# A change to a kernel

A Trainium2 kernel in raw Bass. Each change is traced through the code before it is run; then its result is given, and at the end why.

## The inputs

The reference program's inputs, by name, type and shape:

~~~text
x: float32 [1250, 512]
src: int32 [21250]
dst: int32 [21250]
edge_weight: float32 [21250]
L0_gnn_weight: float32 [512, 512]
L0_gnn_bias: float32 [512]
L0_mix_W_in: float32 [512, 512]
L0_mix_b_in: float32 [512]
L0_mix_Wq: float32 [64, 32]
L0_mix_Wk: float32 [64, 32]
L0_mix_Wv: float32 [64, 64]
L0_mix_W_out: float32 [512, 512]
L0_mix_b_out: float32 [512]
L0_ffn_attn_w: float32 [512, 1]
L0_ffn_attn_b: float32 [1]
L0_ffn_gate_w: float32 [512, 8]
L0_ffn_gate_b: float32 [8]
L0_ffn_w1: float32 [8, 512, 256]
L0_ffn_b1: float32 [8, 256]
L0_ffn_w2: float32 [8, 256, 512]
L0_ffn_b2: float32 [8, 512]
~~~

## The kernel

This version passes the check below. Parts that the changes do not touch are left out, as marked.

~~~python
from contextlib import ExitStack
import numpy as np
import concourse.bass as bass
from concourse import mybir
ALU = mybir.AluOpType
ACT = mybir.ActivationFunctionType
AX = mybir.AxisListType
F32, F16, BF16 = mybir.dt.float32, mybir.dt.float16, mybir.dt.bfloat16
I32, U32 = mybir.dt.int32, mybir.dt.uint32
P = 128
EPS = 1e-5
FAR = -1e30
def build(nc, x, src, dst, edge_weight, gnn_w, gnn_b, w_in, b_in, wq, wk, wv, w_out, b_out,
          attn_w, attn_b, gate_w, gate_b, w1, b1, w2, b2, out):
    N, D = x.shape
    NE = src.shape[0]
    HD, SL = wq.shape
    NH = D // HD
    NX, _, H = w1.shape
    T = (N + P - 1) // P
    NP = T * P
    TAIL = N - (T - 1) * P
    C = D // P
    HC = H // P
    RB = 16
    SEG = P // RB
    SPAN = NP // SEG
    BY_SPAN = (1 << 21) // SPAN + 1
    NB = NP // RB
    WIN = 3
    WE = WIN * P
    NT = NB * WIN
    GB = 512 // SPAN
    NG = (NB + GB - 1) // GB
    EP = 125
    EC = NE // EP
    LOW = 8
    BH = NB // LOW
# ... lines 39 to 41 left out
    Q = 4
    RING = 3
    SLOTS = [2, 1, 1] * T + [3, 3, 4, 4, 3, 3]
    assert sum(SLOTS) * Q == NT
    adj = nc.dram_tensor("adjacency", (NP, NP), F32).ap()
    adj_blocks = adj.rearrange("(b r) (h l) -> b (r h) l", r=RB, h=SEG)
    ctx = ExitStack()
    with ctx:
        def sb(name, shape, dt=F32):
            return ctx.enter_context(nc.sbuf_tensor(name, shape, dt))
        def sem(name):
            return ctx.enter_context(nc.semaphore(name))
        bank = [ctx.enter_context(nc.psum_tensor(f"bank{i}", [P, 512], F32)) for i in range(8)]
        ident = sb("ident", [P, P])
        ones = sb("ones", [P, P])
        iota_i = sb("iota_i", [P, SPAN], I32)
# ... lines 58 to 68 left out
        xn = sb("xn", [P, T, D])
        support = sb("support", [P, T, D])
        w_in_sb = sb("w_in_sb", [P, C, D])
        w_vo = sb("w_vo", [P, C, D])
# ... lines 73 to 105 left out
        q_t = sb("q_t", [P, 2, NP])
        k_max_t = sb("k_max_t", [P, 2])
        k_inv = sb("k_inv", [P, 2])
        mid_t = sb("mid_t", [P, C, P])
        def carve(space, at, rows, dims, dt=F32):
            n = int(np.prod(dims))
            words = n if dt in (F32, I32) else (n + 1) // 2
            flat = space[0:rows, at:at + words]
            if dt is not F32:
                flat = flat.bitcast(dt)
            names = [f"d{i}" for i in range(len(dims))]
            view = flat[:, 0:n].rearrange(f"p ({' '.join(names)}) -> p {' '.join(names)}",
                                          **dict(zip(names[1:], dims[1:]))) if len(dims) > 1 else flat
            return view, at + words
        adj_space = sb("adj_space", [P, T * NP])
        AT = adj_space[:].rearrange("p (t n) -> p t n", t=T)
        at = 0
        w_gnn, at = carve(adj_space, at, P, [C, D])
        w_out_sb, at = carve(adj_space, at, P, [C, D])
        w_in_t, at = carve(adj_space, at, P, [C, D])
        w_qk, at = carve(adj_space, at, P, [C, D])
        hot_hi, at = carve(adj_space, at, EP, [EC, BH], BF16)
        below_lo, at = carve(adj_space, at, EP, [EC, LOW + 1], BF16)
        dst_w, at = carve(adj_space, at, NB, [WE], I32)
        src_w, at = carve(adj_space, at, NB, [WE], I32)
        t_i, at = carve(adj_space, at, NB, [4, WE], I32)
        key_w, at = carve(adj_space, at, NB, [WE])
        assert at <= T * NP
        x2_space = sb("x2_space", [P, C * NP])
        x2_t = x2_space[:].rearrange("p (c n) -> p c n", c=C)
        k_sb, at = carve(x2_space, 0, P, [T, D // 2])
        b_out_b = x2_space[:, at:at + D]
        kxn, at = carve(x2_space, at, P, [2, D])
        kxn_t, at = carve(x2_space, at, P, [C, 2, P])
        place_w, at = carve(x2_space, at, NB, [WE])
        assert at <= C * NP
        hot_space = sb("hot_space", [P, (RING * (3 * P + SPAN) + 2 * P) * Q // 2])
        hot_row, at = carve(hot_space, 0, P, [RING, 3, P, Q], BF16)
        hot_col, at = carve(hot_space, at, P, [RING, SPAN, Q], BF16)
        hot_key, at = carve(hot_space, at, P, [2, P, Q], BF16)
        wgt_r = stage[:].rearrange("p a b n -> p (a b n)")[:, 0:NT]
        junk, at = carve(hot_space, 0, P, [D])
        pool_acc, at = carve(hot_space, at, P, [D])
        pool_add, at = carve(hot_space, at, P, [2, D])
        x_t_space = sb("x_t_space", [P, 2 * C * P])
        x_t, _ = carve(x_t_space, 0, P, [2, C, P])
        k_diag, at = carve(x_t_space, 0, P, [2, P])
        k_max, at = carve(x_t_space, at, P, [D // 2])
        z_sb, _ = carve(x_t_space, 0, P, [2, D])
        s = {}
        def S(name):
            if name not in s:
                s[name] = sem(name)
            return s[name]
        XT, SUP, QK, QT = [[(k, t) for t in range(T)] for k in ("x_t", "support", "qk", "q_t")]
        uses = [
            ["count", "edges"] + [("adj", g) for g in range(0, NG, 2)]
            + [("expert", i) for i in range(0, 2 * T, 4)],
            ["start", "weights"] + ["covered"] + [("adj", g) for g in range(1, NG, 2)]
            + [("expert", i) for i in range(1, 2 * T, 4)],
            ["two_vt", ("w_in_t", 0), ("w_in_t", 2), "b_qk_row"] + XT + ["k_max_t"]
            + [("x2_t", m) for m in range(0, T, 2)] + ["score_max"] + [("expert", i) for i in range(2, 2 * T, 4)],
            [("w_in_t", 1), ("w_in_t", 3), "b_qk"] + QT + ["k_max_b"]
            + [("x2_t", m) for m in range(1, T, 2)] + ["score_b"] + [("expert", i) for i in range(3, 2 * T, 4)],
            [("w_vo", 0), ("w_qk", 0)] + SUP[0::2] + [("kxn", 0), "mid_t"] + [("out", m) for m in range(0, T, 4)]
            + ["pooled"] + [("hid", i) for i in range(0, 12, 4)],
            [("w_vo", 1), ("w_qk", 1)] + SUP[1::2] + [("kxn", 1), ("z", 0)] + [("out", m) for m in range(1, T, 4)]
            + ["gates"] + [("hid", i) for i in range(1, 12, 4)],
            [("w_vo", 2), ("w_qk", 2)] + QK[0::2] + ["k_sum", ("kxn_t", 0), ("z", 1)]
            + [("out", m) for m in range(2, T, 4)] + ["gates_b"] + [("hid", i) for i in range(2, 12, 4)],
            [("w_vo", 3), ("w_qk", 3)] + QK[1::2] + [("kxn_t", 1)] + [("out", m) for m in range(3, T, 4)]
            + [("hid", i) for i in range(3, 12, 4)],
        ]
        turn = {use: (b, n) for b, keys in enumerate(uses) for n, use in enumerate(keys)}
        filled = [sem(f"filled{b}") for b in range(8)]
        drained = [sem(f"drained{b}") for b in range(8)]
        def pt(use):
            return bank[turn[use][0]]
        def wait_free(eng, use):
            b, n = turn[use]
            if n:
                eng.wait_ge(drained[b], n)
        def wait_filled(eng, use):
            b, n = turn[use]
            eng.wait_ge(filled[b], n + 1)
        def wait_drained(eng, use):
            b, n = turn[use]
            eng.wait_ge(drained[b], n + 1)
        def groups_ended(before, after):
            ends = [min((g + 1) * GB, NB) * WIN for g in range(NG)]
            return [g for g in range(NG) if before < ends[g] <= after]
        def slot_tiles(k):
            return Q * sum(SLOTS[:k]), Q * sum(SLOTS[:k + 1])
# ... lines 199 to 202 left out
        tiny = sb("tiny", [P, 64])
        gw_sb = sb("gw_sb", [P, C, NX])
        gb_row = sb("gb_row", [1, NX])
        pooled = sb("pooled", [P, C])
        gate_b2 = sb("gate_b2", [P, 2])
        neg = sb("neg", [P, 2 * T + 1])
        fade = sb("fade", [P, T, 2])
        pool_sum = sb("pool_sum", [P, 1])
        pool_share = sb("pool_share", [P, 1])
        hid = AT[:, 0:4, :]
        e_w1 = AT[:, 4:6, 0:C * H].rearrange("p e (c h) -> p e c h", c=C)
        e_w2 = AT[:, 6:8, 0:HC * D].rearrange("p e (c n) -> p e c n", c=HC)
        e_b2 = AT[:, 8, 0:2 * D].rearrange("p (e n) -> p e n", e=2)
        e_b1 = tiny[:, 32:32 + 2 * HC].rearrange("p (e c) -> p e c", e=2)
        pre = support[:, 0:4, :]
        post = support[:, 4:8, :]
        rep_iota = stage[:, 0, 0, 0:P]
        rep_row = stage[:, 0, 1, 0:P]
        rep_col = stage[:, 0, 2, :]
        rep_acc = stage[:, 1, 0, :]
        rep_key, at = carve(hot_space, 0, EP, [EC])
        rep_place, at = carve(hot_space, at, EP, [EC])
        block = ctx.enter_context(nc.Block())
        @block.sync
        def _(sp):
            as_list = lambda a: a.rearrange("(p c) -> p c", p=EP)
            sp.dma_start(dst_all[:], as_list(dst)).then_inc(S("dst_in"), 16)
            sp.wait_ge(S("x_pad"), 1)
            third = T // 3
            for i in range(3):
                sp.dma_start(x_sb[:, third * i:third * (i + 1), :],
                             x[P * third * i:P * third * (i + 1), :].rearrange("(t p) d -> p t d", p=P)
                             ).then_inc(S(f"x_in{i}"), 16)
            sp.dma_start(x_sb[0:TAIL, T - 1, :], x[P * (T - 1):N, :]).then_inc(S("x_tail"), 16)
            sp.dma_start(w_gnn[:], gnn_w.rearrange("(c p) n -> p c n", p=P)).then_inc(S("w_gnn_in"), 16)
            sp.dma_start(src_all[:], as_list(src)).then_inc(S("list_in"), 16)
            sp.dma_start(w_all[:], as_list(edge_weight)).then_inc(S("list_in"), 16)
            sp.dma_start(b_sum[:], gnn_b.partition_broadcast(P)).then_inc(S("b_sum_in"), 16)
            sp.dma_start(b_out_b, b_out.partition_broadcast(P)).then_inc(S("b_sum_in"), 16)
            sp.dma_start(aw_b[:], attn_w.rearrange("d o -> (d o)").partition_broadcast(P)).then_inc(S("gate_in"), 16)
            sp.dma_start(ab_b[:], attn_b.partition_broadcast(P)).then_inc(S("gate_in"), 16)
            sp.dma_start(gw_sb[:], gate_w.rearrange("(c p) e -> p c e", p=P)).then_inc(S("gate_in"), 16)
            sp.dma_start(gb_row[:], gate_b.rearrange("(o e) -> o e", o=1)).then_inc(S("gate_in"), 16)
            for g in range(NG):
                nb = min(GB, NB - g * GB)
                wait_drained(sp, ("adj", g))
                sp.dma_start(adj_blocks[g * GB:g * GB + nb].rearrange("b q l -> q b l"),
                             stage[:, g % 2, 0:nb, :]).then_inc(S(f"adj_out{g % 2}"), 16)
            for half in range(2):
                sp.wait_ge(S(f"adj_out{half}"), 16 * ((NG + 1 - half) // 2))
            sp.wait_ge(S("missing_known"), 1)
            missing = sp.value_load(missing_i[0:1, 0:1], min_val=-NE, max_val=NE)
            with sp.If(missing != 0):
                with sp.Fori(0, NB) as b:
                    sp.wait_ge(S("block_summed"), b + 1)
                    sp.dma_start(adj_blocks[bass.ds(b, 1)].rearrange("b q l -> q (b l)"),
                                 rep_acc[:]).then_inc(S("block_out"), 16)
                sp.wait_ge(S("block_out"), 16 * NB)
            with sp.Else():
                sp.nop()
            for k in range(T):
                sp.dma_start(AT[:, k, :], adj[P * k:P * (k + 1), :]).then_inc(S(f"adj_in{k}"), 16)
            sp.wait_ge(S("chosen"), 1)
            wait_filled(sp, ("out", T - 1))
            for e in range(2):
                ex = sp.value_load(g_idx[0:1, e:e + 1], min_val=0, max_val=NX - 1)
                sp.dma_start(e_w1[:, e], w1[bass.ds(ex, 1)].rearrange("e (c p) h -> p (e c) h", p=P)
                             ).then_inc(S(f"w1_in{e}"), 16)
                sp.dma_start(e_b1[:, e, :], b1[bass.ds(ex, 1)].rearrange("e (p c) -> p (e c)", p=P)
                             ).then_inc(S(f"b1_in{e}"), 16)
                sp.dma_start(e_w2[:, e], w2[bass.ds(ex, 1)].rearrange("e (p c) h -> p (e c) h", p=P)
                             ).then_inc(S(f"w2_in{e}"), 16)
                sp.dma_start(e_b2[:, e, :], b2[bass.ds(ex, 1)].rearrange("e n -> (e n)").partition_broadcast(P)
                             ).then_inc(S(f"b2_in{e}"), 16)
            for m in range(T):
                rows = P if m < T - 1 else TAIL
                sp.wait_ge(S("y_ready"), m + 1)
                sp.dma_start(out[P * m:P * m + rows, :], x_sb[0:rows, m, :]).then_inc(S("y_out"), 16)
            sp.wait_ge(S("y_out"), 16 * T)
        @block.gpsimd
        def _(pool):
            pool.memset(x_sb[:, T - 1, :], 0.0).then_inc(S("x_pad"), 1)
            pool.iota(iota_i[:], [[1, SPAN]], base=0, channel_multiplier=0).then_inc(S("iota_i"), 1)
            pool.iota(part_i[:], [[0, 1]], base=0, channel_multiplier=1).then_inc(S("iota_i"), 1)
            pool.memset(two_qk[:], 0.0).then_inc(S("two_zero"), 1)
            pool.memset(two_v[:], 0.0).then_inc(S("two_zero"), 1)
            pool.memset(ident[:], 0.0).then_inc(S("const0"), 1)
            pool.memset(is_high[:], 0.0).then_inc(S("const0"), 1)
            pool.memset(above_high[:], 1.0).then_inc(S("const0"), 1)
            pool.memset(tail_far[:], 0.0).then_inc(S("const0"), 1)
            pool.wait_ge(S("const0"), 4)
            pool.affine_select(out=ident[:], in_=ident[:], compare_op=ALU.not_equal, fill=1.0, base=0,
                               pattern=[[-1, P]], channel_multiplier=1).then_inc(S("ident"), 1)
            pool.affine_select(out=is_high[:], in_=is_high[:], compare_op=ALU.not_equal, fill=1.0, base=0,
                               pattern=[[1, BH], [0, LOW]], channel_multiplier=-1).then_inc(S("digits"), 1)
            pool.affine_select(out=above_high[:], in_=above_high[:], compare_op=ALU.is_gt, fill=0.0, base=0,
                               pattern=[[1, BH], [0, LOW]], channel_multiplier=-1).then_inc(S("digits"), 1)
            pool.affine_select(out=tail_far[:], in_=tail_far[:], compare_op=ALU.is_ge, fill=FAR, base=TAIL - 1,
                               pattern=[[0, 1]], channel_multiplier=-1).then_inc(S("const"), 1)
            pool.memset(ones[:], 1.0).then_inc(S("const"), 1)
            pool.memset(mid_t[:], 0.0).then_inc(S("const"), 1)
            pool.wait_ge(S("starts"), 1)
            for dst_sb, table in ((dst_w, dst), (src_w, src), (wgt_w, edge_weight)):
                pool.indirect_dma_start(out=dst_sb[:], out_offset=None, in_=table.rearrange("(e o) -> e o", o=1),
                                        in_offset=bass.IndirectOffsetOnAxis(ap=start_u[:], axis=0)
                                        ).then_inc(S("window_in"), 16)
            pool.wait_ge(S("b_sum_in"), 32)
            pool.tensor_tensor(b_sum[:], b_sum[:], b_out_b, ALU.add).then_inc(S("b_sum"), 1)
            pool.wait_ge(S("b_sum"), 1)
            pool.wait_ge(S("normed"), T)
            for t in range(T):
                pool.tensor_tensor(x_sb[:, t, :], x_sb[:, t, :], b_sum[:], ALU.add).then_inc(S("x_biased"), 1)
        @block.tensor
        def _(pe):
            mm = nc.tensor.matmul
            def end(ins, use):
                ins.then_inc(filled[turn[use][0]], 1)
# ... lines 320 to 394 left out
            def turn_q(t):
                wait_free(pe, ("q_t", t))
                pe.wait_ge(S("q_ready"), t + 1)
                for h in range(2):
                    last = nc.tensor.transpose(pt(("q_t", t))[:, P * h:P * h + P],
                                               q_buf[:, t % 4, P * h:P * h + P], ident[:])
                end(last, ("q_t", t))
# ... lines 402 to 472 left out
                        last = nc.tensor.transpose(pt(("kxn_t", i))[:, (2 * j + h) * P:(2 * j + h + 1) * P],
                                                   kxn[:, h, P * c:P * c + P], ident[:])
# ... lines 475 to 490 left out
            def turn_x2(m):
                wait_free(pe, ("x2_t", m))
                pe.wait_ge(S("normed2"), m + 1)
                for c in range(C):
                    last = nc.tensor.transpose(pt(("x2_t", m))[:, P * c:P * c + P],
                                               xn[:, m, P * c:P * c + P], ident[:])
                end(last, ("x2_t", m))
            for m in range(T + 2):
                if m < T:
                    wait_free(pe, ("out", m))
                    for k in range(T):
                        if m == 0:
                            pe.wait_ge(S(f"adj_in{k}"), 16)
                            wait_drained(pe, ("support", k))
                        mm(pt(("out", m))[:], AT[:, k, P * m:P * m + P], support[:, k, :], start=(k == 0), stop=False)
                    if m == 0:
                        wait_drained(pe, ("q_t", T - 1))
                    for h in range(2):
                        if m == 0:
# ... lines 510 to 513 left out
                if m >= 2:
                    turn_x2(m - 2)
            wait_free(pe, "score_max")
            pe.wait_ge(S("score_top"), T)
            end(nc.tensor.transpose(pt("score_max")[0:1, 0:P], neg[:, 2 * T:2 * T + 1], ident[:]), "score_max")
            wait_drained(pe, "score_max")
            wait_free(pe, "score_b")
            end(mm(pt("score_b")[:, 0:1], ones[0:1, :], tiny[0:1, 1:2], start=True, stop=True), "score_b")
            pe.wait_ge(S("pool_share"), 1)
# ... lines 523 to 526 left out
            end(mm(pt("pooled")[0:1, 8:9], pool_share[:], pool_sum[:], start=True, stop=True), "pooled")
            wait_drained(pe, "pooled")
            wait_free(pe, "gates")
            for c in range(C):
                last = mm(pt("gates")[0:1, 0:NX], pooled[:, c:c + 1], gw_sb[:, c, :], start=(c == 0), stop=(c == C - 1))
            end(last, "gates")
            pe.wait_ge(S("shares"), 1)
            wait_free(pe, "gates_b")
            end(mm(pt("gates_b")[:, 0:2], ones[0:1, :], tiny[0:1, 24:26], start=True, stop=True), "gates_b")
            for i in range(12):
                e, half, chunk = i // 6, i // 3 % 2, i % 3
                n0, n1 = 512 * chunk, min(512 * (chunk + 1), NP)
                wait_free(pe, ("hid", i))
                if i % 6 == 0:
                    pe.wait_ge(S(f"w1_in{e}"), 16)
                    for m in (T - 1, T - 2):
                        wait_drained(pe, ("x2_t", m))
                for c in range(C):
                    last = mm(pt(("hid", i))[:, 0:n1 - n0], e_w1[:, e, c, half:H:HC], x2_t[:, c, n0:n1],
                              start=(c == 0), stop=(c == C - 1))
                end(last, ("hid", i))
            for m in range(T):
                for e in range(2):
                    use = ("expert", 2 * m + e)
                    wait_free(pe, use)
                    if m == 0:
                        pe.wait_ge(S(f"w2_in{e}"), 16)
                        for i in range(6 * e, 6 * e + 6):
                            wait_drained(pe, ("hid", i))
                    for c in range(HC):
                        last = mm(pt(use)[:], hid[:, 2 * e + c, P * m:P * m + P], e_w2[:, e, c, :],
                                  start=(c == 0), stop=(c == HC - 1))
                    end(last, use)
        @block.scalar
        def _(act):
            cp = nc.scalar.copy
            def drain(use, out_ap, in_ap):
                wait_filled(act, use)
                cp(out_ap, in_ap).then_inc(drained[turn[use][0]], 1)
            def drain_x2(m):
                wait_filled(act, ("x2_t", m))
                cp(x2_t[:, :, P * m:P * m + P], pt(("x2_t", m))[:].rearrange("p (c n) -> p c n", c=C)
                   ).then_inc(drained[turn[("x2_t", m)][0]], 1)
            def pool_tile(t):
                if t == 0:
                    return
                act.wait_ge(S("score_top"), t + 1)
                nc.scalar.activation(fade[:, t, :], neg[:, 2 * t:2 * t + 2], ACT.Exp, bias=neg[:, 2 * t + 2:2 * t + 3],
                                     scale=-1.0).then_inc(S("fade"), 1)
                act.wait_ge(S("fade"), t)
                if t >= 3:
                    act.wait_ge(S("pool_added"), 2 * (t - 2))
                nc.scalar.activation(pool_add[:, t % 2, :], xn[:, t, :], ACT.Identity, scale=fade[:, t, 1:2]
                                     ).then_inc(S("pool_add"), 1)
            act.dma_start(w_in_sb[:], w_in.rearrange("(c p) n -> p c n", p=P)).then_inc(S("w_in_in"), 16)
            act.wait_ge(S("two_zero"), 2)
            for i in range(2):
                act.dma_start(two_qk[HD * i:HD * i + HD, 0, i, :], wq).then_inc(S("two_in"), 16)
                act.dma_start(two_qk[HD * i:HD * i + HD, 1, i, :], wk).then_inc(S("two_in"), 16)
                act.dma_start(two_v[HD * i:HD * i + HD, HD * i:HD * i + HD], wv).then_inc(S("two_in"), 16)
            act.dma_start(w_out_sb[:], w_out.rearrange("(c p) n -> p c n", p=P)).then_inc(S("w_out_in"), 16)
            act.dma_start(b_in_col[:], b_in.rearrange("(c p) -> p c", p=P),
                          allow_slow_non_contiguous=True).then_inc(S("b_in_in"), 16)
            drain("two_vt", two_vt[:], pt("two_vt")[:, 0:P])
            for p in range(C):
                drain(("w_in_t", p), w_in_t[:, p, :], pt(("w_in_t", p))[:])
            act.wait_ge(S("variances"), 1)
            act.wait_ge(S("eps"), 1)
            nc.scalar.activation(spread[:], moments[:, :, 1], ACT.Sqrt, bias=eps[:]).then_inc(S("spread"), 1)
            for p in range(C):
# ... lines 597 to 601 left out
            def groups(k):
                for g in groups_ended(*slot_tiles(k)):
                    nb = min(GB, NB - g * GB)
                    if g >= 2:
                        act.wait_ge(S(f"adj_out{g % 2}"), 16 * (g // 2))
                    drain(("adj", g), stage[:, g % 2, 0:nb, :].rearrange("p b l -> p (b l)"),
                          pt(("adj", g))[:, 0:nb * SPAN])
            for t in range(T + 2):
                if t < T:
                    if t >= 2:
                        wait_filled(act, ("qk", t - 2))
                    drain(("x_t", t), x_t[:, t % 2].rearrange("p c n -> p (c n)"), pt(("x_t", t))[:])
                    groups(3 * t)
# ... lines 615 to 617 left out
                if 1 <= t <= T:
                    act.wait_ge(S("q_less"), t)
                    nc.scalar.activation(q_buf[:, (t - 1) % 4, :], q_buf[:, (t - 1) % 4, :], ACT.Exp
                                         ).then_inc(S("q_exp"), 1)
                if t >= 2:
                    wait_filled(act, ("q_t", t - 2))
                    cp(q_t[:, :, P * (t - 2):P * (t - 1)],
                       pt(("q_t", t - 2))[:, 0:2 * P].rearrange("p (h n) -> p h n", h=2)
                       ).then_inc(drained[turn[("q_t", t - 2)][0]], 1)
            groups(3 * T)
            groups(3 * T + 1)
            act.wait_ge(S("k_less"), 1)
            nc.scalar.activation(k_sb[:], k_sb[:], ACT.Exp).then_inc(S("k_exp"), 1)
            for k in range(3 * T + 2, len(SLOTS)):
# ... lines 632 to 636 left out
            for m in range(T):
                act.wait_ge(S("moments2"), m + 1)
                nc.scalar.activation(spread[:, m:m + 1], moments[:, m, 1:2], ACT.Sqrt, bias=eps[:]
                                     ).then_inc(S("spread2"), 1)
# ... lines 641 to 646 left out
            pool_tile(T - 1)
            act.wait_ge(S("score_far"), 1)
            nc.scalar.activation(pool_share[:], neg[:, 2 * T:2 * T + 1], ACT.Exp, bias=tiny[:, 2:3], scale=-1.0
                                 ).then_inc(S("pool_share"), 1)
            act.wait_ge(S("gate_less"), 1)
            nc.scalar.activation(tiny[0:1, 8:8 + NX], tiny[0:1, 8:8 + NX], ACT.Exp, accum_out=tiny[0:1, 5:6]
                                 ).then_inc(S("gate_exp"), 1)
            nc.scalar.activation(tiny[0:1, 16:18], tiny[0:1, 16:18], ACT.Exp).then_inc(S("gate_exp"), 1)
            for i in range(12):
                e, half, chunk = i // 6, i // 3 % 2, i % 3
                n0, n1 = 512 * chunk, min(512 * (chunk + 1), NP)
                wait_filled(act, ("hid", i))
                if i % 6 == 0:
                    act.wait_ge(S(f"b1_in{e}"), 16)
                nc.scalar.activation(hid[:, 2 * e + half, n0:n1], pt(("hid", i))[:, 0:n1 - n0], ACT.Gelu,
                                     bias=e_b1[:, e, half:half + 1]).then_inc(drained[turn[("hid", i)][0]], 1)
            for i in range(2 * T):
                act.wait_ge(S("pre"), i + 1)
                if i >= 4:
                    act.wait_ge(S("y_ready"), (i - 4) // 2 + 1)
                nc.scalar.activation(post[:, i % 4, :], pre[:, i % 4, :], ACT.Gelu).then_inc(S("post"), 1)
        @block.vector
        def _(v):
            link_count = [0]
            def link(ins):
                link_count[0] += 1
                ins.then_inc(S("v_link"), 1)
                v.wait_ge(S("v_link"), link_count[0])
# ... lines 675 to 695 left out
            def moments_of(t):
                link(nc.vector.bn_stats(stats[:, t, :], x_sb[:, t, :]))
                return nc.vector.bn_aggr(moments[:, t, :], stats[:, t, :])
# ... lines 699 to 701 left out
            wait_filled(v, "count")
            nc.vector.tensor_copy(count_sb[:], pt("count")[0:BH, 0:LOW + 1]).then_inc(drained[0], 1)
            wait_filled(v, "start")
            link(tt(start_parts[:], pt("start")[0:NB, 0:LOW], low_mask[0:NB, :], ALU.mult))
            link(tr(start_f[:, 0:1], start_parts[:], AX.X, ALU.add))
            tt(start_f[:, 1:2], start_f[:, 0:1], pt("start")[0:NB, 16:17], ALU.add).then_inc(drained[1], 1)
            wait_drained(v, "start")
            ts(start_u[:], start_f[:, 1:2], float(NE - WE), None, ALU.min).then_inc(S("starts"), 1)
# ... lines 710 to 786 left out
            def share_q(t):
                v.wait_ge(S("q_exp"), t + 1)
                q = q_buf[:, t % 4, :].rearrange("p (h s) -> p h s", h=NH)
                link(tr(q_red[:, t, 1, :], q, AX.X, ALU.add))
                link(nc.vector.reciprocal(q_red[:, t, 2, :], q_red[:, t, 1, :]))
                tt(q, q, q_red[:, t, 2, :].unsqueeze(2).to_broadcast([P, NH, SL]), ALU.mult
                   ).then_inc(S("q_ready"), 1)
# ... lines 794 to 826 left out
            with v.If(missing != 0):
# ... lines 828 to 841 left out
                with v.Fori(0, NB) as b:
# ... lines 843 to 845 left out
                    with v.Fori(0, EC) as c:
# ... lines 847 to 850 left out
                        v.wait_ge(S("rep_done"), b * EC + c + 1)
                        tt(rep_acc, rep_acc, bank[0][:, 0:SPAN], ALU.add).then_inc(S("rep_added"), 1)
                        v.wait_ge(S("rep_added"), b * EC + c + 1)
                        v.nop()
# ... lines 855 to 859 left out
            wait_filled(v, "k_sum")
            nc.vector.reciprocal(k_inv[:], pt("k_sum")[:, 0:2]).then_inc(drained[turn["k_sum"][0]], 1)
            wait_drained(v, "k_sum")
            v.wait_ge(S("b_sum"), 1)
            for h in range(2):
                wait_filled(v, ("kxn", h))
                ts(kxn[:, h, :], pt(("kxn", h))[:], k_inv[:, h:h + 1], None, ALU.mult
                   ).then_inc(drained[turn[("kxn", h)][0]], 1)
            wait_filled(v, "mid_t")
            v.wait_ge(S("b_in_in"), 16)
            for p in range(C):
                for i in range(2):
# ... lines 872 to 875 left out
                    if (p, i) == (C - 1, 1):
                        last.then_inc(drained[turn["mid_t"][0]], 1)
                    else:
                        link(last)
            def pool_update(t):
                v.wait_ge(S("pool_add"), t)
                if t == 1:
                    before, total = xn[:, 0, :], ones[:, 0:1]
                else:
                    before, total = pool_acc, pool_sum[:]
                    v.wait_ge(S("pool_added"), 2 * (t - 1))
                nc.vector.scalar_tensor_tensor(out=pool_acc, in0=before, scalar=fade[:, t, 0:1],
                                               in1=pool_add[:, t % 2, :], op0=ALU.mult, op1=ALU.add
                                               ).then_inc(S("pool_added"), 1)
                nc.vector.scalar_tensor_tensor(out=pool_sum[:], in0=total, scalar=fade[:, t, 0:1],
                                               in1=fade[:, t, 1:2], op0=ALU.mult, op1=ALU.add
                                               ).then_inc(S("pool_added"), 1)
            v.wait_ge(S("x_biased"), T)
            v.wait_ge(S("gate_in"), 64)
            for m in range(T + 1):
                if m < T:
                    wait_filled(v, ("out", m))
                    tt(x_sb[:, m, :], x_sb[:, m, :], pt(("out", m))[:], ALU.add
                       ).then_inc(drained[turn[("out", m)][0]], 1)
                    wait_drained(v, ("out", m))
                    moments_of(m).then_inc(S("moments2"), 1)
# ... lines 902 to 915 left out
                    before = 2 * t if t else 1
                    tt(neg[:, 2 * t + 2:2 * t + 3], neg[:, before:before + 1], neg[:, 2 * t + 1:2 * t + 2], ALU.min
                       ).then_inc(S("score_top"), 1)
                    v.wait_ge(S("score_top"), t + 1)
                    if t >= 2:
                        pool_update(t - 1)
            wait_filled(v, "score_max")
            tr(tiny[0:1, 1:2], pt("score_max")[0:1, 0:P], AX.X, ALU.min).then_inc(drained[turn["score_max"][0]], 1)
            pool_update(T - 1)
            wait_filled(v, "score_b")
            nc.vector.tensor_copy(tiny[:, 2:3], pt("score_b")[:, 0:1]).then_inc(drained[turn["score_b"][0]], 1)
            wait_drained(v, "score_b")
            v.sem_inc(S("score_far"), 1)
            wait_filled(v, "pooled")
            nc.vector.tensor_copy(pooled[:], pt("pooled")[:, 0:C]).then_inc(S("pooled"), 1)
            nc.vector.reciprocal(tiny[0:1, 4:5], pt("pooled")[0:1, 8:9]).then_inc(drained[turn["pooled"][0]], 1)
            wait_drained(v, "pooled")
            wait_filled(v, "gates")
            nc.vector.scalar_tensor_tensor(out=tiny[0:1, 8:8 + NX], in0=pt("gates")[0:1, 0:NX], scalar=tiny[0:1, 4:5],
                                           in1=gb_row[:], op0=ALU.mult, op1=ALU.add
                                           ).then_inc(drained[turn["gates"][0]], 1)
            wait_drained(v, "gates")
            link(nc.vector.max(tiny[0:1, 16:24], tiny[0:1, 8:8 + NX]))
            nc.vector.max_index(g_idx[:], tiny[0:1, 16:24], tiny[0:1, 8:8 + NX]).then_inc(S("chosen"), 1)
            link(nc.vector.tensor_copy(tiny[0:1, 6:7], tiny[0:1, 16:17]))
            v.wait_ge(S("chosen"), 1)
            ts(tiny[0:1, 8:24], tiny[0:1, 8:24], tiny[0:1, 6:7], None, ALU.subtract).then_inc(S("gate_less"), 1)
            v.wait_ge(S("gate_exp"), 2)
            link(nc.vector.reciprocal(tiny[0:1, 7:8], tiny[0:1, 5:6]))
            link(ts(tiny[0:1, 16:18], tiny[0:1, 16:18], tiny[0:1, 7:8], None, ALU.mult))
            link(tt(tiny[0:1, 26:27], tiny[0:1, 16:17], tiny[0:1, 17:18], ALU.add))
            link(ts(tiny[0:1, 26:27], tiny[0:1, 26:27], 1e-9, None, ALU.add))
            link(nc.vector.reciprocal(tiny[0:1, 27:28], tiny[0:1, 26:27]))
            ts(tiny[0:1, 24:26], tiny[0:1, 16:18], tiny[0:1, 27:28], None, ALU.mult).then_inc(S("shares"), 1)
            wait_filled(v, "gates_b")
            nc.vector.tensor_copy(gate_b2[:], pt("gates_b")[:, 0:2]).then_inc(drained[turn["gates_b"][0]], 1)
            wait_drained(v, "gates_b")
            def combine(m):
                v.wait_ge(S("post"), 2 * m + 2)
                link(nc.vector.scalar_tensor_tensor(out=x_sb[:, m, :], in0=post[:, 2 * m % 4, :], scalar=gate_b2[:, 0:1],
                                                    in1=x_sb[:, m, :], op0=ALU.mult, op1=ALU.add))
                nc.vector.scalar_tensor_tensor(out=x_sb[:, m, :], in0=post[:, (2 * m + 1) % 4, :],
                                               scalar=gate_b2[:, 1:2], in1=x_sb[:, m, :], op0=ALU.mult,
                                               op1=ALU.add).then_inc(S("y_ready"), 1)
            for m in range(T):
                for e in range(2):
                    i = 2 * m + e
                    wait_filled(v, ("expert", i))
                    if m == 0:
                        v.wait_ge(S(f"b2_in{e}"), 16)
                    if i >= 4:
                        v.wait_ge(S("post"), i - 3)
                    tt(pre[:, i % 4, :], pt(("expert", i))[:], e_b2[:, e, :], ALU.add
                       ).then_inc(drained[turn[("expert", i)][0]], 1)
                    wait_drained(v, ("expert", i))
                    v.sem_inc(S("pre"), 1)
                if m >= 1:
                    combine(m - 1)
            combine(T - 1)
_INS = ["x", "src", "dst", "edge_weight", "L0_gnn_weight", "L0_gnn_bias", "L0_mix_W_in", "L0_mix_b_in", "L0_mix_Wq",
        "L0_mix_Wk", "L0_mix_Wv", "L0_mix_W_out", "L0_mix_b_out", "L0_ffn_attn_w", "L0_ffn_attn_b", "L0_ffn_gate_w",
        "L0_ffn_gate_b", "L0_ffn_w1", "L0_ffn_b1", "L0_ffn_w2", "L0_ffn_b2"]
def kernel(**inputs):
# ... lines 979 to 982 left out
    for name in _INS:
        a = np.ascontiguousarray(inputs[name])
        arrays[f"in_{name}"] = a
        args.append(nc.dram_tensor(f"in_{name}", a.shape, mybir.dt.from_np(a.dtype), kind="ExternalInput").ap())
    shape = tuple(inputs["x"].shape)
    args.append(nc.dram_tensor("out_y", shape, F32, kind="ExternalOutput").ap())
# ... lines 989 to 992 left out
~~~

## The check

Each version is built for the chip and then run in the instruction-level simulator with its race detector on. The run must end, and the outputs must be finite and agree with the reference within bounds. A version can fail by a data race, a semaphore race, a deadlock, NaN or inf, wrong values, a read of memory that it has not written, or a refusal by the build. The simulator fills memory that was never written with NaN and refuses most reads of bytes that still belong to an earlier tile.

## Change 1, to the kernel above

~~~diff
--- before.py
+++ after.py
@@ -7,6 +7,7 @@
 AX = mybir.AxisListType
 F32, F16, BF16 = mybir.dt.float32, mybir.dt.float16, mybir.dt.bfloat16
 I32, U32 = mybir.dt.int32, mybir.dt.uint32
+F32R = mybir.dt.float32r
 P = 128
 EPS = 1e-5
 FAR = -1e30
@@ -47,8 +48,13 @@
     adj_blocks = adj.rearrange("(b r) (h l) -> b (r h) l", r=RB, h=SEG)
     ctx = ExitStack()
     with ctx:
+        place = {}
         def sb(name, shape, dt=F32):
-            return ctx.enter_context(nc.sbuf_tensor(name, shape, dt))
+            tensor = ctx.enter_context(nc.sbuf_tensor(name, shape, dt))
+            place[name] = nc.sbuf_base - int(np.prod(shape[1:])) * (2 if dt in (F16, BF16) else 4)
+            return tensor
+        def over(name, shape, dt, space, at=0):
+            return nc.alloc_sbuf_tensor_at(name, shape, dt, offset=place[space] + at)
         def sem(name):
             return ctx.enter_context(nc.semaphore(name))
         bank = [ctx.enter_context(nc.psum_tensor(f"bank{i}", [P, 512], F32)) for i in range(8)]
@@ -132,7 +138,6 @@
         key_w, at = carve(adj_space, at, NB, [WE])
         assert at <= T * NP
         x2_space = sb("x2_space", [P, C * NP])
-        x2_t = x2_space[:].rearrange("p (c n) -> p c n", c=C)
         k_sb, at = carve(x2_space, 0, P, [T, D // 2])
         b_out_b = x2_space[:, at:at + D]
         kxn, at = carve(x2_space, at, P, [2, D])
@@ -164,16 +169,16 @@
             ["start", "weights"] + ["covered"] + [("adj", g) for g in range(1, NG, 2)]
             + [("expert", i) for i in range(1, 2 * T, 4)],
             ["two_vt", ("w_in_t", 0), ("w_in_t", 2), "b_qk_row"] + XT + ["k_max_t"]
-            + [("x2_t", m) for m in range(0, T, 2)] + ["score_max"] + [("expert", i) for i in range(2, 2 * T, 4)],
+            + [("x2_t", m) for m in range(0, T, 2)]  + [("expert", i) for i in range(2, 2 * T, 4)],
             [("w_in_t", 1), ("w_in_t", 3), "b_qk"] + QT + ["k_max_b"]
-            + [("x2_t", m) for m in range(1, T, 2)] + ["score_b"] + [("expert", i) for i in range(3, 2 * T, 4)],
+            + [("x2_t", m) for m in range(1, T, 2)]  + [("expert", i) for i in range(3, 2 * T, 4)],
             [("w_vo", 0), ("w_qk", 0)] + SUP[0::2] + [("kxn", 0), "mid_t"] + [("out", m) for m in range(0, T, 4)]
             + ["pooled"] + [("hid", i) for i in range(0, 12, 4)],
             [("w_vo", 1), ("w_qk", 1)] + SUP[1::2] + [("kxn", 1), ("z", 0)] + [("out", m) for m in range(1, T, 4)]
             + ["gates"] + [("hid", i) for i in range(1, 12, 4)],
             [("w_vo", 2), ("w_qk", 2)] + QK[0::2] + ["k_sum", ("kxn_t", 0), ("z", 1)]
-            + [("out", m) for m in range(2, T, 4)] + ["gates_b"] + [("hid", i) for i in range(2, 12, 4)],
-            [("w_vo", 3), ("w_qk", 3)] + QK[1::2] + [("kxn_t", 1)] + [("out", m) for m in range(3, T, 4)]
+            + [("out", m) for m in range(2, T, 4)] + ["score_max", "gates_b"] + [("hid", i) for i in range(2, 12, 4)],
+            [("w_vo", 3), ("w_qk", 3)] + QK[1::2] + [("kxn_t", 1)] + [("out", m) for m in range(3, T, 4)] + ["score_b"]
             + [("hid", i) for i in range(3, 12, 4)],
         ]
         turn = {use: (b, n) for b, keys in enumerate(uses) for n, use in enumerate(keys)}
@@ -209,13 +214,22 @@
         fade = sb("fade", [P, T, 2])
         pool_sum = sb("pool_sum", [P, 1])
         pool_share = sb("pool_share", [P, 1])
-        hid = AT[:, 0:4, :]
-        e_w1 = AT[:, 4:6, 0:C * H].rearrange("p e (c h) -> p e c h", c=C)
-        e_w2 = AT[:, 6:8, 0:HC * D].rearrange("p e (c n) -> p e c n", c=HC)
-        e_b2 = AT[:, 8, 0:2 * D].rearrange("p (e n) -> p e n", e=2)
+        x2_hi = over("x2_hi", [P, C, NP], F32R, "adj_space")
+        x2_lo = over("x2_lo", [P, C, NP], F32R, "adj_space", 4 * C * NP)
+        assert 2 * C < T
+        e_w1 = AT[:, 2 * C:2 * C + 2, 0:C * H].rearrange("p e (c h) -> p e c h", c=C)
+        e_w2 = over("e_w2", [P, 2, HC, D], F32, "w_in_sb")
+        e_b2 = over("e_b2", [P, 2, D], F32, "w_vo")
         e_b1 = tiny[:, 32:32 + 2 * HC].rearrange("p (e c) -> p e c", e=2)
-        pre = support[:, 0:4, :]
-        post = support[:, 4:8, :]
+        w1_hi = over("w1_hi", [P, 2, HC, C, P], F32R, "x2_space")
+        w1_lo = over("w1_lo", [P, 2, HC, C, P], F32R, "x2_space", 8 * C * H)
+        w2_hi = over("w2_hi", [P, 2, HC, D], F32R, "q_t")
+        w2_lo = over("w2_lo", [P, 2, HC, D], F32R, "hot_space")
+        hid_hi = over("hid_hi", [P, 2 * HC, NP], F32R, "xn")
+        hid_lo = over("hid_lo", [P, 2 * HC, NP], F32R, "support")
+        hid = over("hid", [P, 2, 512], F32, "x_t_space")
+        pre = over("pre", [P, 4, D], F32, "adj_space")
+        post = over("post", [P, 4, D], F32, "adj_space", 16 * D)
         rep_iota = stage[:, 0, 0, 0:P]
         rep_row = stage[:, 0, 1, 0:P]
         rep_col = stage[:, 0, 2, :]
@@ -530,32 +544,39 @@
             for c in range(C):
                 last = mm(pt("gates")[0:1, 0:NX], pooled[:, c:c + 1], gw_sb[:, c, :], start=(c == 0), stop=(c == C - 1))
             end(last, "gates")
-            pe.wait_ge(S("shares"), 1)
-            wait_free(pe, "gates_b")
-            end(mm(pt("gates_b")[:, 0:2], ones[0:1, :], tiny[0:1, 24:26], start=True, stop=True), "gates_b")
             for i in range(12):
                 e, half, chunk = i // 6, i // 3 % 2, i % 3
                 n0, n1 = 512 * chunk, min(512 * (chunk + 1), NP)
                 wait_free(pe, ("hid", i))
                 if i % 6 == 0:
-                    pe.wait_ge(S(f"w1_in{e}"), 16)
                     for m in (T - 1, T - 2):
                         wait_drained(pe, ("x2_t", m))
-                for c in range(C):
-                    last = mm(pt(("hid", i))[:, 0:n1 - n0], e_w1[:, e, c, half:H:HC], x2_t[:, c, n0:n1],
-                              start=(c == 0), stop=(c == C - 1))
+                for w, x2 in ((w1_hi, x2_hi), (w1_hi, x2_lo), (w1_lo, x2_hi)):
+                    if w is w1_hi and x2 is x2_hi:
+                        pe.wait_ge(S("w1_hi"), 2 * e + half + 1)
+                    if w is w1_lo:
+                        pe.wait_ge(S("w1_lo"), 2 * e + half + 1)
+                    for c in range(C):
+                        last = mm(pt(("hid", i))[:, 0:n1 - n0], w[:, e, half, c, :], x2[:, c, n0:n1],
+                                  start=(w is w1_hi and x2 is x2_hi and c == 0), stop=(w is w1_lo and c == C - 1))
                 end(last, ("hid", i))
+                if i == 1:
+                    pe.wait_ge(S("shares"), 1)
+                    wait_free(pe, "gates_b")
+                    end(mm(pt("gates_b")[:, 0:2], ones[0:1, :], tiny[0:1, 24:26], start=True, stop=True), "gates_b")
             for m in range(T):
                 for e in range(2):
                     use = ("expert", 2 * m + e)
                     wait_free(pe, use)
                     if m == 0:
-                        pe.wait_ge(S(f"w2_in{e}"), 16)
-                        for i in range(6 * e, 6 * e + 6):
-                            wait_drained(pe, ("hid", i))
-                    for c in range(HC):
-                        last = mm(pt(use)[:], hid[:, 2 * e + c, P * m:P * m + P], e_w2[:, e, c, :],
-                                  start=(c == 0), stop=(c == HC - 1))
+                        pe.wait_ge(S("w2_hi"), e + 1)
+                        pe.wait_ge(S("w2_lo"), e + 1)
+                        pe.wait_ge(S("hid_lo"), 6 * e + 6)
+                    for a, w in ((hid_hi, w2_hi), (hid_lo, w2_hi), (hid_hi, w2_lo)):
+                        for c in range(HC):
+                            last = mm(pt(use)[:], a[:, HC * e + c, P * m:P * m + P], w[:, e, c, :],
+                                      start=(a is hid_hi and w is w2_hi and c == 0),
+                                      stop=(w is w2_lo and c == HC - 1))
                     end(last, use)
         @block.scalar
         def _(act):
@@ -565,8 +586,8 @@
                 cp(out_ap, in_ap).then_inc(drained[turn[use][0]], 1)
             def drain_x2(m):
                 wait_filled(act, ("x2_t", m))
-                cp(x2_t[:, :, P * m:P * m + P], pt(("x2_t", m))[:].rearrange("p (c n) -> p c n", c=C)
-                   ).then_inc(drained[turn[("x2_t", m)][0]], 1)
+                cp(x2_hi[:, :, P * m:P * m + P], pt(("x2_t", m))[:].rearrange("p (c n) -> p c n", c=C)
+                   ).then_inc(S("x2_hi"), 1)
             def pool_tile(t):
                 if t == 0:
                     return
@@ -652,14 +673,30 @@
             nc.scalar.activation(tiny[0:1, 8:8 + NX], tiny[0:1, 8:8 + NX], ACT.Exp, accum_out=tiny[0:1, 5:6]
                                  ).then_inc(S("gate_exp"), 1)
             nc.scalar.activation(tiny[0:1, 16:18], tiny[0:1, 16:18], ACT.Exp).then_inc(S("gate_exp"), 1)
+            def round_w1(e):
+                act.wait_ge(S(f"w1_in{e}"), 16)
+                for half in range(HC):
+                    cp(w1_hi[:, e, half], e_w1[:, e, :, half:H:HC]).then_inc(S("w1_hi"), 1)
+            def round_w2(e):
+                act.wait_ge(S(f"w2_in{e}"), 16)
+                cp(w2_hi[:, e], e_w2[:, e]).then_inc(S("w2_hi"), 1)
+            round_w1(0)
             for i in range(12):
                 e, half, chunk = i // 6, i // 3 % 2, i % 3
                 n0, n1 = 512 * chunk, min(512 * (chunk + 1), NP)
                 wait_filled(act, ("hid", i))
                 if i % 6 == 0:
                     act.wait_ge(S(f"b1_in{e}"), 16)
-                nc.scalar.activation(hid[:, 2 * e + half, n0:n1], pt(("hid", i))[:, 0:n1 - n0], ACT.Gelu,
+                if i >= 2:
+                    act.wait_ge(S("hid_lo"), i - 1)
+                nc.scalar.activation(hid[:, i % 2, 0:n1 - n0], pt(("hid", i))[:, 0:n1 - n0], ACT.Gelu,
                                      bias=e_b1[:, e, half:half + 1]).then_inc(drained[turn[("hid", i)][0]], 1)
+                wait_drained(act, ("hid", i))
+                cp(hid_hi[:, HC * e + half, n0:n1], hid[:, i % 2, 0:n1 - n0]).then_inc(S("hid_hi"), 1)
+                if i == 1:
+                    round_w1(1)
+                if i in (3, 5):
+                    round_w2(i // 4)
             for i in range(2 * T):
                 act.wait_ge(S("pre"), i + 1)
                 if i >= 4:
@@ -890,6 +927,11 @@
                 nc.vector.scalar_tensor_tensor(out=pool_sum[:], in0=total, scalar=fade[:, t, 0:1],
                                                in1=fade[:, t, 1:2], op0=ALU.mult, op1=ALU.add
                                                ).then_inc(S("pool_added"), 1)
+            def rest_x2(m):
+                v.wait_ge(S("x2_hi"), m + 1)
+                tt(x2_lo[:, :, P * m:P * m + P], pt(("x2_t", m))[:].rearrange("p (c n) -> p c n", c=C),
+                   x2_hi[:, :, P * m:P * m + P].bitcast(F32), ALU.subtract
+                   ).then_inc(drained[turn[("x2_t", m)][0]], 1)
             v.wait_ge(S("x_biased"), T)
             v.wait_ge(S("gate_in"), 64)
             for m in range(T + 1):
@@ -919,6 +961,8 @@
                     v.wait_ge(S("score_top"), t + 1)
                     if t >= 2:
                         pool_update(t - 1)
+                if 2 <= m < T:
+                    rest_x2(m - 2)
             wait_filled(v, "score_max")
             tr(tiny[0:1, 1:2], pt("score_max")[0:1, 0:P], AX.X, ALU.min).then_inc(drained[turn["score_max"][0]], 1)
             pool_update(T - 1)
@@ -926,6 +970,8 @@
             nc.vector.tensor_copy(tiny[:, 2:3], pt("score_b")[:, 0:1]).then_inc(drained[turn["score_b"][0]], 1)
             wait_drained(v, "score_b")
             v.sem_inc(S("score_far"), 1)
+            rest_x2(T - 2)
+            rest_x2(T - 1)
             wait_filled(v, "pooled")
             nc.vector.tensor_copy(pooled[:], pt("pooled")[:, 0:C]).then_inc(S("pooled"), 1)
             nc.vector.reciprocal(tiny[0:1, 4:5], pt("pooled")[0:1, 8:9]).then_inc(drained[turn["pooled"][0]], 1)
@@ -947,9 +993,29 @@
             link(ts(tiny[0:1, 26:27], tiny[0:1, 26:27], 1e-9, None, ALU.add))
             link(nc.vector.reciprocal(tiny[0:1, 27:28], tiny[0:1, 26:27]))
             ts(tiny[0:1, 24:26], tiny[0:1, 16:18], tiny[0:1, 27:28], None, ALU.mult).then_inc(S("shares"), 1)
-            wait_filled(v, "gates_b")
-            nc.vector.tensor_copy(gate_b2[:], pt("gates_b")[:, 0:2]).then_inc(drained[turn["gates_b"][0]], 1)
-            wait_drained(v, "gates_b")
+            def rest_w1(e):
+                for half in range(HC):
+                    v.wait_ge(S("w1_hi"), 2 * e + half + 1)
+                    tt(w1_lo[:, e, half], e_w1[:, e, :, half:H:HC], w1_hi[:, e, half].bitcast(F32), ALU.subtract
+                       ).then_inc(S("w1_lo"), 1)
+            def rest_w2(e):
+                v.wait_ge(S("w2_hi"), e + 1)
+                tt(w2_lo[:, e], e_w2[:, e], w2_hi[:, e].bitcast(F32), ALU.subtract).then_inc(S("w2_lo"), 1)
+            rest_w1(0)
+            for i in range(12):
+                e, half, chunk = i // 6, i // 3 % 2, i % 3
+                n0, n1 = 512 * chunk, min(512 * (chunk + 1), NP)
+                v.wait_ge(S("hid_hi"), i + 1)
+                wait_drained(v, ("hid", i))
+                tt(hid_lo[:, HC * e + half, n0:n1], hid[:, i % 2, 0:n1 - n0],
+                   hid_hi[:, HC * e + half, n0:n1].bitcast(F32), ALU.subtract).then_inc(S("hid_lo"), 1)
+                if i == 1:
+                    wait_filled(v, "gates_b")
+                    nc.vector.tensor_copy(gate_b2[:], pt("gates_b")[:, 0:2]).then_inc(drained[turn["gates_b"][0]], 1)
+                    wait_drained(v, "gates_b")
+                    rest_w1(1)
+                if i in (3, 5):
+                    rest_w2(i // 4)
             def combine(m):
                 v.wait_ge(S("post"), 2 * m + 2)
                 link(nc.vector.scalar_tensor_tensor(out=x_sb[:, m, :], in0=post[:, 2 * m % 4, :], scalar=gate_b2[:, 0:1],
~~~

### Trace

1. The hunks, in order.
- `F32R` is added. `sb` records an offset in `place`, and `over` lays a second tensor at a recorded offset.
- `x2_t` as a buffer is dropped.
- "score_max" moves from bank 2 to bank 6, "score_b" from bank 3 to bank 7.
- `x2_hi`, `x2_lo`, `pre`, `post` lie on adj_space; `e_w2` on w_in_sb; `e_b2` on w_vo; `w1_hi`/`w1_lo` on x2_space; `w2_hi` on q_t; `w2_lo` on hot_space; `hid_hi` on xn; `hid_lo` on support; `hid` on x_t_space.
- PE: three-term products for hid and expert; gates_b now follows hid 1.
- ACT: `drain_x2` writes `x2_hi` and increments S("x2_hi"); `round_w1`, `round_w2` and a `hid_hi` copy are new.
- Vector: `rest_x2`, `rest_w1`, `rest_w2` and the `hid_lo` loop are new, and rest_x2 now raises drained for x2_t.

2. Sizes. SLOTS sums to 4T+20, so 16T+80 = NT = 24T and T = 10, NP = 1280. The 512-column banks give D = 512 and C = 4; two halves of hid give HC = 2, H = 256. `2 * C < T` is 8 < 10, and `e_w1` takes AT rows 8 and 9, C*H = 1024 ≤ 1280 words each.

3. Do the overlays fit, in words?
- x2_hi and x2_lo are 5120 each: AT rows 0-3 and 4-7 of 12800 words.
- w1_hi and w1_lo are 2048 each, the second at 8*C*H = 8192 bytes, in 5120.
- w2_hi is 2048 in q_t's 2560; w2_lo is 2048 in hot_space's (3*544+256)*2 = 3776.
- hid_hi and hid_lo are 4*1280 = 5120, equal to xn and support.
- hid is 1024 in 1024; e_w2 is 2048 in 2048; e_b2 is 1024 in 2048.
- pre takes words 0-2047 and post 2048-4095, at 16*D = 8192 bytes.

All fit. The recorded offset assumes sbuf_base grows by the exact byte size; every named space is a multiple of 64 bytes, so rounding up to that changes nothing.

4. x2_hi is written while PE still reads AT for later "out" tiles. Is that a race? Out m reads `AT[:, k, P * m:P * m + P]`, and x2_hi for tile m is written at `x2_hi[:, :, P * m:P * m + P]`, which is AT[:, 0:4, the same columns]. x2_lo is the same columns of rows 4-7. Tile 0 is written while out 3 may run, but out 3 reads columns 384-511. The write of tile m waits for x2_t m filled, which PE issues after out m. The Trainium skill's TensorE page states that matmuls complete in program order, so out m has finished. Columns disjoint; closed for m = 0, 5 and 9 alike.

5. The SP loads into AT rows 8-9, w_in_sb and w_vo follow `wait_filled(sp, ("out", T - 1))`. PE's reads of the adjacency are then over, as are its earlier weight products. e_w1 shares no row with x2_hi or x2_lo.

6. Other overlays: who last read the old bytes?
- w1_hi follows w1_in, hence out 9, hence the kxn/z work and x_biased. w1_lo follows w1_hi.
- w2_hi over q_t: out 9 was q_t's last reader.
- w2_lo covers junk, pool_acc and pool_add exactly. Vector has already passed `wait_filled(v, "pooled")`, after PE's read of pool_acc.
- hid over z_sb and hid_hi over xn: ACT waits hid 0 filled, and PE did its x2 transposes and pooled product before that.
- hid_lo over support: after hid 0 as well.
- pre over x2_hi: Vector waits expert 0 filled, which PE issues after hid 11, the last x2_hi reader. post follows pre.

No overlap is left open.

7. Bank bookkeeping. Bank 6 runs out 2, out 6, score_max, gates_b, hid 2, 6, 10; bank 7 runs out 3, out 7, score_b, hid 3, 7, 11. PE issues gates_b after hid 1 and before hid 2, matching the list. Vector raises drained in the same sequence, ACT afterwards. In banks 2 and 3, x2_t 8 and 9 are now followed by expert 2 and 3. In x2_t, ACT reads, then Vector waits x2_hi ≥ m+1 and reads; PE refills only after drained. No two engines share a bank at once.

8. Can rest_x2 stall? Vector trip m = 5 calls rest_x2(3), needing ACT's fourth drain_x2. PE issues turn_x2(3) in trip 5 after out 5, needing normed2 4 and x2_t 1 drained; rest_x2(1) ran in Vector trip 3. The ACT calls to drain_x2 are in lines 641-646, left out; their lag behind m is not visible. With PE's own lag of two, ACT trip 5 needs only moments2 6, which Vector raises before rest_x2(3). pool_tile(4) there would need score_top 5, raised in Vector trip 5 before rest_x2(3). On the last trips, rest_x2(7) comes in trip 9, and 8 and 9 follow score_far. PE's turn_x2(9) needs x2_t 7 drained, which is met. The printed lines give no cycle.

9. The hid phase.
- PE hid 0 waits w1_hi ≥ 1 and w1_lo ≥ 1. ACT runs round_w1(0) after the gate Exp; Vector runs rest_w1(0) after shares.
- i = 1: ACT raises hid_hi to 2, then does round_w1(1). Vector reaches gates_b once hid_hi = 2; PE's gates_b waits only for shares. Then hid 2 may start.
- i = 2: ACT waits hid_lo ≥ 1, so slot 0 of hid is free again.
- i = 3 and 5: `i // 4` gives 0 and 1; rest_w2 waits w2_hi 1 and 2.
- i = 6: e = 1, w1_hi ≥ 3 and w1_lo ≥ 3, both from the i = 1 work.
- i = 11: ACT waits hid_lo ≥ 10; Vector raises 12.

Experts wait hid_lo 6 and 12, w2_hi and w2_lo e+1. No cycle, and each operand has its writer.

10. Legality and values. Each F32R operand is written by a copy or subtract whose output is F32R, and both matmul operands are F32R. The tensor_tensor calls take at most one PSUM input, as the PSUM page requires. SBUF inputs all start at partition 0. The start flags fall on the first product only (hi·hi, c = 0); stop on lo, c = 3 or 1. `e_w1[:, e, :, half:H:HC]` is [128, 4, 128], matching w1_hi[:, e, half]. The dropped lo·lo term is small, so values should stay near full precision. The Trainium skill does not say how many bits float32r keeps.

11. Weighing. No printed line yields a fault. The riskiest new access is ACT writing x2_hi into AT while PE reads AT; it is closed by the identical column range `P * m:P * m + P` with out m ordered before turn_x2(m). What remains uncertain is the unseen place of drain_x2 on ACT, and the builder's view of overlaid tensors. The forecast is a pass.

Verdict before the run: it passes the check (chance of passing: 80 in 100).

### Result

The version passed the check.

## Why change 1 passed

A near version deadlocked:

~~~text
DeadlockException: Deadlock detected!
simulate(): machine quiescent with 5 timeline(s) still parked — deadlock:
  Core 0: ACT waits for PE, PE waits for ACT.
  The program has branches, so an instruction said to be still to come may never run.
  Core 0: ACT is stuck at I-2777 (EventSemaphore, just before kernel.py:692): filled6 (Sem106) is 14 and must be >= 15. PE I-2167 (Matmult, kernel.py:560) would add 1, but comes 12 instructions after I-2154, where PE is stuck; 2 more instructions would add to it.
[cut]
~~~

From that version to this one:

~~~diff
--- before.py
+++ after.py
@@ -1011,10 +1011,10 @@
                    hid_hi[:, HC * e + half, n0:n1].bitcast(F32), ALU.subtract).then_inc(S("hid_lo"), 1)
                 if i == 1:
+                    wait_filled(v, "gates_b")
+                    nc.vector.tensor_copy(gate_b2[:], pt("gates_b")[:, 0:2]).then_inc(drained[turn["gates_b"][0]], 1)
+                    wait_drained(v, "gates_b")
                     rest_w1(1)
                 if i in (3, 5):
                     rest_w2(i // 4)
-            wait_filled(v, "gates_b")
-            nc.vector.tensor_copy(gate_b2[:], pt("gates_b")[:, 0:2]).then_inc(drained[turn["gates_b"][0]], 1)
-            wait_drained(v, "gates_b")
             def combine(m):
                 v.wait_ge(S("post"), 2 * m + 2)
~~~

Bank 6 is the tight spot. Its uses end `["score_max", "gates_b"]` and then hid 2, so PE cannot write hid 2 until Vector has drained gates_b. In this version Vector does that at `if i == 1:`, before it asks for `hid_hi` 3.

The near version drained gates_b after all twelve trips. At i = 2 Vector would wait for `hid_hi` ≥ 3, ACT would need hid 2 filled, and PE would need drained6 ≥ 14, which only the later copy out of gates_b can give before hid 2 is filled.

Counting bank 6: 2 weight uses, 5 qk, k_sum, kxn_t, z, 2 out, score_max and gates_b make 14, so hid 2 is the fifteenth. The message shows ACT with filled6 at 14, needing 15. I-2154 is where PE is stuck and I-2167 comes 12 instructions later; filled6 at 14 means that gates_b is filled, and hid 2's `w1_hi` and `w1_lo` waits ask only for what hid 0 already had, so PE is at hid 2's `wait_free`. The message names only ACT and PE: ACT's activation of hid 2 also adds to drained6, but only once hid 2 is filled. Vector's place is read from the code.

The rule is from the code: a bank's next use waits for the previous use to be drained, so that drain must not lie behind that next use. In this version, gates_b needs only `shares` and score_max drained, both earlier in Vector's order.

On a chip. No chip run of this version is shown, and a pass in the simulator leaves that open.

The trace in hindsight. The forecast was right. Steps 7 and 9 decided it: bank 6's order, then Vector reaching gates_b once `hid_hi` is 2, before hid 2.

Step 9 is false in "PE's gates_b waits only for shares": `wait_free(pe, "gates_b")` also waits for drained6 ≥ 13, which score_max's drain meets before `shares` is raised. The conclusion stands.

Step 8 rested on left-out lines for where ACT calls `drain_x2` and for how score_top is indexed; step 6's last readers of q_t also lie partly in left-out lines. The passing run settles the doubts on these and on the overlaid tensors, for the simulator.

To carry over. When a small use shares a PSUM bank's turn order with a pipelined loop, check that the engine draining it does so before it waits, through any other engine, on the bank's next use.
